# A change to a kernel

A Trainium2 kernel in raw Bass. Each change is traced through the code before it is run; then its result is given, and at the end why.

## The inputs

From the reference program:

~~~python
kernel_name = 'mk_perceiver_d2_seqx_r8_e969d4'
~~~

The reference program's inputs, by name, type and shape:

~~~text
x: float32 [16, 64, 256]
ctx_512: float32 [16, 128, 64]
L0_xattn_Wq: float32 [2048, 256]
L0_xattn_w_kc_q: float32 [16, 128, 192]
L0_xattn_w_kc_kv: float32 [16, 128, 64]
L0_xattn_W_qr: float32 [16, 192, 64]
L0_xattn_W_kr: float32 [16, 64, 64]
L0_xattn_Wo: float32 [256, 2048]
L0_attn_Wq: float32 [256, 256]
L0_attn_Wk: float32 [256, 256]
L0_attn_Wv: float32 [256, 256]
L0_attn_Wo: float32 [256, 256]
L0_ffn_SU_ug: float32 [256]
L0_ffn_SU_dp: float32 [1024]
L0_ffn_Wscale_ug: float32 [2048]
L0_ffn_Wscale_dp: float32 [256]
L0_ffn_W_up: float32 [1024, 256]
L0_ffn_W_gate: float32 [1024, 256]
L0_ffn_W_down: float32 [256, 1024]
L1_xattn_Wq: float32 [256, 256]
L1_xattn_Wkv_expand: float32 [512, 64]
L1_xattn_Wout: float32 [256, 256]
L1_attn_W_qkv: float32 [8192, 256]
L1_attn_W_z: float32 [4096, 256]
L1_attn_W_a: float32 [32, 256]
L1_attn_W_b: float32 [32, 256]
L1_attn_conv_w: float32 [8192, 4]
L1_attn_A_log: float32 [32]
L1_attn_dt_bias: float32 [32]
L1_attn_norm_w: float32 [128]
L1_attn_W_out: float32 [256, 4096]
L1_ffn_gate_w: float32 [32, 256]
L1_ffn_Wg: float32 [32, 96, 256]
L1_ffn_Wu: float32 [32, 96, 256]
L1_ffn_Wd: float32 [32, 256, 96]
~~~

## The kernel

This version passes the check below. Parts that the changes do not touch are left out, as marked.

~~~python
import numpy as np
import concourse.bass as bass
from concourse import mybir
from contextlib import ExitStack
F32 = mybir.dt.float32
ALU = mybir.AluOpType
ACT = mybir.ActivationFunctionType
AX = mybir.AxisListType
P = 128
B, S, D = 16, 64, 256
TILES = B * S // P
DC = D // P
L, DCTX = 128, 64
H0, K0, CQ, R0 = 16, 128, 192, 64
HQ = CQ // 2
NH, HD = 16, 16
PAIRS = NH // 2
INTER = 1024
IC = INTER // P
HK, HV, DK = 16, 32, 128
NE, TOPK, EI = 32, 8, 96
MC = NE * EI // P
MB = NE * EI // 512
LEVELS = 6
BIG = 1e30
def shape_constants():
# ... lines 27 to 54 left out
    sq, cq = rope(S, CQ)
    put("cosq", np.concatenate([cq[:, :HQ].T, cq[:, HQ:].T], axis=1))
    put("sinq", np.concatenate([sq[:, :HQ].T, sq[:, HQ:].T], axis=1))
    sk, ck = rope(L, DCTX)
    sk = sk * np.where(np.arange(DCTX) < DCTX // 2, -1.0, 1.0)
    put("cosk", ck)
    put("sink", sk)
# ... lines 62 to 70 stand in the diff
            return ctx.enter_context(nc.sbuf_tensor(name, shape, F32))
        def semaphores(ctx, names, phase=""):
            made = {n: nc.alloc_semaphore(phase + n) for n in names.split()}
            def retire():
                nc.clear_and_free_semaphores(list(made.values()))
                nc.all_engine_barrier()
            ctx.callback(retire)
            return made
        X = sb(root, "X", [P, TILES, D])
        con = sb(root, "con", [P, CONSTS.shape[1]])
        HT = sb(root, "HT", [P, DC, B * S])
        bn = sb(root, "bn", [P, 2, 6])
        mv = sb(root, "mv", [P, 2, 2])
        ve = sb(root, "ve", [P, 2, 1])
        rstd = sb(root, "rstd", [P, 2, 1])
        hn = sb(root, "hn", [P, 2, D])
        carrier = sb(root, "carrier", [P, 1])
        PS = root.enter_context(nc.psum_tensor("PS", [P, 8, 512], F32))
        def C(name, rows=P):
            o, n = CONST_AT[name]
            return con[0:rows, o:o + n]
        def over(ap, n):
            return ap.unsqueeze(1).broadcast_to([ap.shape[0], n, ap.shape[1]])
        def each(ap, n):
            return ap.unsqueeze(2).broadcast_to([ap.shape[0], ap.shape[1], n])
        def norm_stats(v, i, p, stats, n):
            v.bn_stats(bn[:, p, :], X[:, bass.ds(i * 2 + p, 1), :]).then_inc(stats, 1)
            v.wait_ge(stats, n * 4 + 1)
            v.memset(carrier[:, :], 0.0)
            v.bn_aggr(mv[:, p, :], bn[:, p, :]).then_inc(stats, 1)
            v.wait_ge(stats, n * 4 + 2)
            v.tensor_scalar(ve[:, p, :], mv[:, p, 1:2], 1e-5, None, ALU.add).then_inc(stats, 1)
        def norm_root(g, n, p, stats, rooted):
            g.wait_ge(stats, n * 4 + 3)
            g.tensor_tensor(rstd[:, p, :], ve[:, p, :], C("mhalf")[:, 0:1], ALU.pow).then_inc(rooted, 1)
        def norm_apply(v, i, p, stats, rooted, turned, n):
# ... lines 107 to 110 left out
        def norm_turn(pe, n, p, bank, stats, turned):
# ... lines 112 to 115 left out
        def hT_psum(bank):
            return PS[:, bank, 0:D].rearrange("p (c n) -> p c n", c=DC)
        mid = root.enter_context(ExitStack())
        kvr = sb(mid, "kvr", [P, B, DCTX])
        kvT = sb(mid, "kvT", [DCTX, B, L])
        cxT = sb(mid, "cxT", [DCTX, B, L])
        TTd = nc.dram_tensor("queries_scratch", (DCTX, B, H0, S), F32, kind="Internal").ap()
        W2 = sb(mid, "W2", [P, H0 // 2, D])
        with ExitStack() as ctx:
# ... lines 125 to 127 left out
            s = semaphores(ctx, "p0_in p0_x p0_kv p0_dve p0_stats0 p0_stats1 p0_root0 p0_root1 p0_turned0 p0_turned1 p0_hT0 p0_hT1")
            with nc.Block() as block:
                @block.sync
                def _(sp):
                    sp.dma_start(con[:, :], d["consts"]).then_inc(s["p0_x"], 16)
                    sp.dma_start(X[:, :, :], d["x"].rearrange("(n b) s c -> (b s) n c", b=2)).then_inc(s["p0_x"], 16)
                    sp.dma_start(cxT[:, :, :], d["ctxT"]).then_inc(s["p0_in"], 16)
# ... lines 135 to 138 left out
                def _(v):
# ... lines 140 to 146 left out
                    v.tensor_tensor(kvT[:, :, :], cxT[:, :, :], over(C("coskT", DCTX), B), ALU.mult).then_inc(s["p0_dve"], 1)
                    v.tensor_tensor(cxr[:, :, :], cxr[:, :, :], over(C("sinkT", DCTX), B), ALU.mult).then_inc(s["p0_dve"], 1)
                    v.tensor_tensor(kvr[:, :, :], cx[:, :, :], over(C("cosk"), B), ALU.mult).then_inc(s["p0_dve"], 1)
                    v.tensor_tensor(cr[:, :, :], cr[:, :, :], over(C("sink"), B), ALU.mult).then_inc(s["p0_dve"], 1)
                    v.wait_ge(s["p0_dve"], 2)
                    v.tensor_tensor(kvT[:, :, :], kvT[:, :, :], cxr[:, :, :], ALU.add).then_inc(s["p0_kv"], 1)
                    v.wait_ge(s["p0_dve"], 4)
                    v.tensor_tensor(kvr[:, :, :], kvr[:, :, :], cr[:, :, :], ALU.add).then_inc(s["p0_kv"], 1)
# ... lines 155 to 161 left out
                def _(pe):
                    for p in range(2):
                        pe.sem_inc(s[f"p0_turned{p}"], 1)
                    with pe.Fori(0, TILES // 2) as i:
                        for p in range(2):
                            pe.wait_ge(s[f"p0_hT{p}"], i + 1)
                            norm_turn(pe, i, p, p, s[f"p0_stats{p}"], s[f"p0_turned{p}"])
                @block.scalar
                def _(a):
                    for p in range(2):
                        a.sem_inc(s[f"p0_hT{p}"], 1)
                    with a.Fori(0, TILES // 2) as i:
# ... lines 174 to 183 stand in the diff
            cw = sb(ctx, "cw", [P, 2, DC, CQ])
            mw = sb(ctx, "mw", [HQ, 2, 2, DCTX])
            ra = sb(ctx, "ra", [HQ, 2, 512])
            rb = sb(ctx, "rb", [HQ, 2, 512])
            rc = sb(ctx, "rc", [HQ, 2, 512])
# ... lines 189 to 195 stand in the diff
                    def load(h, p):
                        sp.dma_start(wk[:, p, :], d["l0x_k"][bass.ds(h, 1), :, :].rearrange("a p n -> (a p) n")).then_inc(s[f"p1_w{p}"], 16)
                        sp.dma_start(wr[:, p, :], d["l0x_r"][bass.ds(h, 1), :, :].rearrange("a p n -> (a p) n")).then_inc(s[f"p1_w{p}"], 16)
# ... lines 199 to 204 stand in the diff
                            sp.dma_start(TTd[:, f * 8:(f + 1) * 8, bass.ds(h, 1), :].rearrange("p b a s -> p b (a s)"), tts[:, f, :].rearrange("p (b s) -> p b s", s=S)).then_inc(s[f"p1_st{f}"], 16)
                    with sp.Fori(0, H0 // 2 - 1) as i:
                        for p in range(2):
                            sp.wait_ge(s["p1_w2"], i * 2 + p + 1)
                            load(i * 2 + p + 2, p)
                            store(i * 2 + p)
                    for h in (H0 - 2, H0 - 1):
# ... lines 212 to 266 stand in the diff
                        return over(C(name, HQ)[:, c * S:(c + 1) * S], 512 // S)
                    def view(ap):
                        return ap.rearrange("p (b s) -> p b s", s=S)
                    with v.Fori(0, H0 // 2) as i:
                        for p in range(2):
                            h = i * 2 + p
                            for f in range(2):
                                prod, rope = s[f"p1_prod{f}"], s[f"p1_rope{f}"]
                                q0, q1 = view(PS[0:HQ, 2 + 2 * f, :]), view(PS[0:HQ, 3 + 2 * f, :])
                                v.wait_ge(s[f"p1_q{f}"], h + 1)
                                v.wait_ge(s[f"p1_t{f}"], h + 1)
# ... lines 278 to 280 left out
                                v.tensor_tensor(view(rd[:, f, :]), q0, table("sinq", 1), ALU.mult).then_inc(prod, 1)
                                v.wait_ge(prod, h * 4 + 2)
# ... lines 283 to 296 stand in the diff
                @block.sync
# ... lines 298 to 318 stand in the diff
        ctd = sb(ctx, "ctd", [DCTX, 2, 2, 2, S])
        hTd = sb(ctx, "hTd", [P, 2, DC, 2, 2, S])
        b1 = sb(ctx, "b1", [P, 2, 2048])
        b2 = sb(ctx, "b2", [P, 2, 2048])
        b3 = sb(ctx, "b3", [P, 2, 2048])
        hT = sb(ctx, "hT", [P, 2, DC, P])
        qT = sb(ctx, "qT", [P, 2, DC, P])
        oT = sb(ctx, "oT", [P, 2, DC, P])
# ... lines 327 to 333 stand in the diff
            return bass.ds(i * 2 + p, 1)
        def queries(p):
            return b1[0:DCTX, p, :].rearrange("p (b g n) -> p b g n", b=2, n=P)
        def probs0(p):
            return b2[:, p, :].rearrange("p (g l) -> p g l", l=L)
        def probsT0(p, b):
            return b1[:, p, b * 1024:(b + 1) * 1024].rearrange("p (g h s) -> p g h s", h=2, s=S)
        def ctxT(p):
            return b3[:, p, 0:1024].rearrange("p (g n) -> p g n", n=P)
        def keys(p, c, b):
            o = (c * 2 + b) * 512
            return b1[:, p, o:o + 512]
        def probs(p):
            return b2[:, p, 0:1024].rearrange("p (h s) -> p h s", s=S)
        def probsT(p):
            return b3[:, p, 0:1024].rearrange("p (g n) -> p g n", n=P)
        def banks(p, a, n):
            return PS[:, 4 * p + a:4 * p + a + n, :].rearrange("p k n -> p (k n)")
# ... lines 352 to 366 stand in the diff
                    sp.dma_start(kr[:, p, :, :], kvr[:, bass.ds(t * 2, 2), :]).then_inc(s[f"tt{p}"], 16)
# ... lines 368 to 374 stand in the diff
                    for p in range(2):
                        sp.wait_ge(s[f"aout{p}"], i * 2 + 2)
# ... lines 377 to 388 stand in the diff
                def turn(i, q, p):
                    norm_turn(pe, i * 4 + q, p, 4 * p, s[f"stats{p}"], s[f"turned{p}"])
                def attention(i, a, p):
                    n = i * 2 + a
                    wq, wo = (aw[:, :, 0:D], aw[:, :, 3 * D:4 * D]) if a == 0 else (xw[:, :, 0:D], xw[:, :, D:2 * D])
# ... lines 394 to 456 left out
                with pe.Fori(0, TURNS) as i:
# ... lines 458 to 491 left out
                    for p in range(2):
                        pe.wait_ge(s[f"fx{p}"], i + 1)
                        for c in range(DC):
                            pe.matmul(PS[:, 4 * p + 1, c * P:(c + 1) * P], C("had"), hT[:, p, 0, :], start=True, stop=False)
# ... lines 496 to 501 stand in the diff
                            for k in range(DC):
                                mm = pe.matmul(PS[:, 4 * p + m // 4, (m % 4) * P:(m % 4 + 1) * P], ug[:, k, m * P:(m + 1) * P],
                                               qT[:, p, k, :], start=(k == 0), stop=(k == DC - 1))
                        mm.then_inc(s[f"ug{p}"], 1)
                    for p in range(2):
                        pe.wait_ge(s[f"fy{p}"], i * 2 + 2)
                        for m in range(IC):
                            mm = pe.matmul(PS[:, 4 * p, 0:D], b3[:, p, m * P:(m + 1) * P], dn[:, m, :],
                                           start=(m == 0), stop=(m == IC - 1))
# ... lines 511 to 513 left out
                    narrow(i, 1)
                    for p in range(2):
                        turn(i, 3, p)
# ... lines 517 to 523 stand in the diff
                    n = i * 4 + q
                    a.wait_ge(s[f"turned{p}"], n + 2)
                    if q == 1:
                        for c in range(DC):
                            x = a.activation(hT[:, p, c, :], PS[:, 4 * p, c * P:(c + 1) * P], ACT.Copy, scale=su[:, c:c + 1])
                        x.then_inc(s[f"fx{p}"], 1)
                    elif q == 3:
                        a.activation(HT[:, :, bass.ds(i * 2 * P + p * P, P)], hT_psum(4 * p), ACT.Copy).then_inc(s[f"hT{p}"], 1)
                    else:
# ... lines 533 to 536 left out
                        a.activation(hT[:, p, :, :], hT_psum(4 * p), ACT.Copy).then_inc(s[f"hT{p}"], 1)
                def narrow(i, k):
                    n = i * 2 + k
                    for p in range(2):
                        a.wait_ge(s[f"qkv{p}"], n + 1)
                        a.activation(qT[:, p, :, :], PS[:, 4 * p + 2, 0:D].rearrange("p (c n) -> p c n", c=DC), ACT.Copy).then_inc(s[f"q{p}"], 1)
                        for h in range(2):
                            r = slice(64 * h, 64 * h + S)
                            a.activation(vb[r, p, :, h, :], PS[r, 4 * p + 1, :].rearrange("p (g h d) -> p g h d", h=2, d=HD)[:, :, h, :],
                                         ACT.Copy).then_inc(s[f"vv{p}"], 1)
# ... lines 547 to 549 left out
                    for p in range(2):
                        a.wait_ge(s[f"atp{p}"], n + 1)
                        a.activation(b3[:, p, 0:1024], banks(p, 0, 2), ACT.Copy).then_inc(s[f"apt{p}"], 1)
                    for p in range(2):
                        a.wait_ge(s[f"av{p}"], n + 1)
                        a.activation(oT[:, p, :, :], PS[:, 4 * p + 2, 0:D].rearrange("p (c n) -> p c n", c=DC), ACT.Copy).then_inc(s[f"ot{p}"], 1)
                with a.Fori(0, TURNS) as i:
# ... lines 557 to 559 left out
                    for p in range(2):
                        for b in range(2):
                            a.wait_ge(s[f"tp{p}"], i * 2 + b + 1)
                            a.activation(b1[:, p, b * 1024:(b + 1) * 1024], banks(p, 2 * b, 2), ACT.Copy).then_inc(s[f"pt{p}"], 1)
                    for p in range(2):
                        for b in range(2):
                            a.wait_ge(s[f"cx{p}"], i * 2 + b + 1)
                            a.activation(ctxT(p)[:, :, b * S:(b + 1) * S], PS[:, 4 * p + 2 * b, :].rearrange("p (g s) -> p g s", s=S),
                                         ACT.Copy).then_inc(s[f"ct{p}"], 1)
# ... lines 569 to 577 left out
                    for p in range(2):
                        a.wait_ge(s[f"ug{p}"], i + 1)
                        a.activation(b2[:, p, 0:1024], banks(p, 2, 2), ACT.Tanh, scale=0.5).then_inc(s[f"th{p}"], 1)
                    for p in range(2):
                        copy_hT(i, 2, p)
                    narrow(i, 1)
                    for p in range(2):
                        copy_hT(i, 3, p)
# ... lines 586 to 591 stand in the diff
                            norm_root(g, i * 4 + q, p, s[f"stats{p}"], s[f"root{p}"])
            @block.vector
# ... lines 594 to 601 stand in the diff
                        v.wait_ge(prep, k)
# ... lines 603 to 616 stand in the diff
                    v.reciprocal(rs[:, p, :], rs[:, p, :]).then_inc(sem, 1)
                    v.wait_ge(sem, n * 3 + 2)
                    v.tensor_tensor(x, x, each(rs[:, p, :], x.shape[2]), ALU.mult).then_inc(sem, 1)
                def residual(i, p, bank, ready, n, done):
                    v.wait_ge(ready, n)
                    v.tensor_tensor(X[:, tile(i, p), :], X[:, tile(i, p), :], PS[:, bank, 0:D].unsqueeze(1), ALU.add).then_inc(done, 1)
# ... lines 623 to 629 left out
                def narrow(i, a):
                    n = i * 2 + a
                    for p in range(2):
                        v.wait_ge(s[f"qkv{p}"], n + 1)
                        for c in range(DC):
                            for b in range(2):
                                o = D + c * P + b * S
                                v.tensor_tensor(keys(p, c, b).rearrange("p (h s) -> p h s", s=S),
                                                over(PS[:, 4 * p, o:o + S], 8), each(C("head"), S), ALU.mult).then_inc(s[f"kb{p}"], 1)
                    for p in range(2):
# ... lines 640 to 645 left out
                        v.tensor_reduce(mx[:, p, :], x, AX.X, ALU.max).then_inc(sem, 1)
                        v.wait_ge(sem, n * 3 + 2)
                        v.tensor_tensor(x, x, each(mx[:, p, :], S), ALU.subtract).then_inc(sem, 1)
# ... lines 649 to 653 left out
                with v.Fori(0, TURNS) as i:
                    for p in range(2):
                        v.wait_ge(s[f"sc{p}"], i + 1)
                        x, sem = banks(p, 0, 4).rearrange("p (g l) -> p g l", l=L), s[f"sm{p}"]
                        v.tensor_reduce(mx[:, p, :], x, AX.X, ALU.max).then_inc(sem, 1)
                        v.wait_ge(sem, i * 2 + 1)
                        v.tensor_tensor(probs0(p), x, each(mx[:, p, :], L), ALU.subtract).then_inc(sem, 1)
# ... lines 661 to 668 left out
                    for p in range(2):
                        v.wait_ge(s[f"th{p}"], i + 1)
                        v.scalar_tensor_tensor(b3[:, p, 0:1024], b2[:, p, 0:1024], 1.0, banks(p, 2, 2), ALU.add, ALU.mult).then_inc(s[f"fy{p}"], 1)
                        v.wait_ge(s[f"fy{p}"], i * 2 + 1)
                        v.tensor_tensor(b3[:, p, 0:1024], b3[:, p, 0:1024], banks(p, 0, 2), ALU.mult).then_inc(s[f"fy{p}"], 1)
# ... lines 674 to 678 left out
def phase3(nc, d, sb, semaphores, C, over, each, X, HT, PS, carrier):
    TK = B * S
    with ExitStack() as ctx:
        ga = sb(ctx, "ga", [P, TILES, 2 * HV])
        with ExitStack() as c2:
# ... lines 684 to 688 left out
            s = semaphores(c2, "ab_in ab_mm ab_v ab_a")
            av, bv = ab[:, :, 0:HV], ab[:, :, HV:2 * HV]
            ea, eb = e[:, :, 0:HV], e[:, :, HV:2 * HV]
            with nc.Block() as block:
                @block.sync
                def _(sp):
                    sp.dma_start(wab[:, :, :], d["gdn_ab"]).then_inc(s["ab_in"], 16)
                    sp.dma_start(al[:, :], d["gdn_al"].partition_broadcast(P)).then_inc(s["ab_in"], 16)
# ... lines 697 to 706 left out
                def _(v):
                    ps = PS[:, 0, :].rearrange("p (n h) -> p n h", n=TILES)
                    v.wait_ge(s["ab_mm"], 1)
                    v.tensor_tensor(av, ps[:, :, 0:HV], over(dtb[:, :], TILES), ALU.add).then_inc(s["ab_v"], 1)
# ... lines 711 to 763 left out
        s = semaphores(ctx, "win zin cin oin nin zz zt z2 pj tap conv th y sq ss kk gj gm dps e et ed nm rr rq av pd vt vc vs at ats "
# ... lines 765 to 773 left out
        def twice(ap):
            return ap.unsqueeze(2).broadcast_to([P, TILES, 2, S])
        def blocks(ap, b):
            return ap[64 * b:64 * b + S, :, 64 * b:64 * b + S]
        def bank(k):
# ... lines 779 to 785 stand in the diff
                def head(j):
                    return d["gdn_w"][bass.ds(j, 1), :, :].rearrange("a p n -> (a p) n")
# ... lines 788 to 1003 left out
            def _(a):
# ... lines 1005 to 1025 left out
                def split(dst, hv, b0, done):
                    for b in range(2):
                        a.activation(blocks(dst[:, hv, :, :], b),
                                     blocks(wide(b0).rearrange("p (n t) -> p n t", t=P), b), ACT.Copy).then_inc(done, 1)
# ... lines 1030 to 1164 left out
            def _(v):
# ... lines 1166 to 1200 left out
                def chain(j, beside):
# ... lines 1202 to 1206 left out
                    for k in range(1, LEVELS):
                        for hv in range(2):
                            v.wait_ge(s["x"], j * 10 + (k - 1) * 2 + hv + 1)
                            v.tensor_tensor(Xs[:, hv, :, :], bank(4 + hv), over(C(f"lvl{k}"), TILES), ALU.mult).then_inc(s["xs"], 1)
# ... lines 1211 to 1226 left out
                    for hv in range(2):
                        v.wait_ge(s["us"], j * 2 + hv + 1)
                        v.tensor_reduce(ms[:, hv, :], sq[:, hv, :].rearrange("p (n c) -> p n c", c=DK), AX.X, ALU.add).then_inc(s["ms"], 1)
# ... lines 1230 to 1237 left out
                    v.tensor_tensor(dl[:, 0, :, :], dl[:, 0, :, :], each(ms[:, 0, :], DK), ALU.mult).then_inc(s["og0"], 1)
# ... lines 1239 to 1262 left out
def phase4(nc, d, sb, semaphores, C, over, each, X, PS, carrier, norm_stats, norm_root, norm_apply, norm_turn, hT_psum):
    W = NE * EI
    with ExitStack() as ctx:
        wr = sb(ctx, "w_router", [P, DC, NE])
        wg = sb(ctx, "wg", [P, DC, W])
        wu = sb(ctx, "wu", [P, DC, W])
# ... lines 1269 to 1274 left out
        lm = sb(ctx, "lm", [P, 2, 1])
        top = sb(ctx, "top", [P, 2, TOPK])
# ... lines 1277 to 1289 stand in the diff
                for p in range(2):
                    pe.sem_inc(s[f"turned{p}"], 1)
                pe.wait_ge(s["wsm"], 16)
                with pe.Fori(0, TILES // 2) as i:
                    for p in range(2):
                        pe.wait_ge(s[f"res{p}"], i + 1)
                        norm_turn(pe, i, p, 4 * p, s[f"stats{p}"], s[f"turned{p}"])
                    for p in range(2):
                        pe.wait_ge(s[f"hT{p}"], i + 1)
# ... lines 1299 to 1308 stand in the diff
                                    mm = pe.matmul(PS[:, 4 * p + 2 * (m % 2) + o, :], hT[:, p, k, :], w[:, k, m * 512:(m + 1) * 512],
                                                   start=(k == 0), stop=(k == DC - 1))
                            mm.then_inc(s[f"gu{p}"], 1)
                    pe.wait_ge(s["wdn"], 16)
                    for p in range(2):
                        pe.wait_ge(s[f"y{p}"], (i + 1) * (2 * MB + 1) + 4)
                        for m in range(MB + 1):
                            if m < MB:
                                pe.wait_ge(s[f"aT{p}"], i * MB + m + 1)
# ... lines 1318 to 1321 left out
                            if m > 0:
                                pe.wait_ge(s[f"aT{p}"], i * MB + m + 2)
# ... lines 1324 to 1327 left out
                        mm.then_inc(s[f"dn{p}"], 1)
            @block.scalar
            def _(a):
                for p in range(2):
                    a.sem_inc(s[f"aT{p}"], 2)
                with a.Fori(0, TILES // 2) as i:
                    for p in range(2):
                        a.wait_ge(s[f"turned{p}"], i + 2)
                        a.activation(hT[:, p, :, :], hT_psum(4 * p), ACT.Copy).then_inc(s[f"hT{p}"], 1)
# ... lines 1337 to 1339 left out
                    for p in range(2):
                        for m in range(MB):
                            a.wait_ge(s[f"gu{p}"], i * MB + m + 1)
                            a.activation(th[:, p, m % 2, :], PS[:, 4 * p + 2 * (m % 2), :], ACT.Tanh, scale=0.5).then_inc(s[f"th{p}"], 1)
                    for p in range(2):
                        for m in range(MB):
                            a.wait_ge(s[f"ht{p}"], i * MB + m + 1)
                            a.activation(acT[:, p, m * 512:(m + 1) * 512], PS[:, 4 * p + m % 2, :], ACT.Copy).then_inc(s[f"aT{p}"], 1)
# ... lines 1348 to 1353 left out
            def _(v):
# ... lines 1355 to 1357 left out
                with v.Fori(0, TILES // 2) as i:
# ... lines 1359 to 1362 left out
                    for p in range(2):
                        rt = s[f"rt{p}"]
                        v.wait_ge(s[f"lgt{p}"], i + 1)
                        v.tensor_reduce(lm[:, p, :], PS[:, 4 * p + 3, 0:NE], AX.X, ALU.max).then_inc(rt, 1)
                        v.wait_ge(rt, i * 6 + 1)
                        v.tensor_scalar(lg[:, p, :], PS[:, 4 * p + 3, 0:NE], lm[:, p, :], None, ALU.subtract).then_inc(rt, 1)
                    for p in range(2):
# ... lines 1370 to 1376 left out
                        v.tensor_reduce(lm[:, p, :], top[:, p, :], AX.X, ALU.add).then_inc(rt, 1)
# ... lines 1378 to 1383 left out
                    for p in range(2):
                        yy = s[f"y{p}"]
                        y0 = i * (2 * MB + 1) + 4
                        for m in range(MB):
                            out = act[:, p, m * 512:(m + 1) * 512]
                            v.wait_ge(s[f"th{p}"], i * MB + m + 1)
# ... lines 1390 to 1392 left out
                        v.wait_ge(yy, y0 + 2 * MB)
                        x = act[:, p, :].rearrange("p (e i) -> p e i", i=EI)
                        v.tensor_tensor(x, x, each(rw[:, p, :], EI), ALU.mult).then_inc(yy, 1)
                    for p in range(2):
                        v.wait_ge(s[f"dn{p}"], i + 1)
                        t = bass.ds(i * 2 + p, 1)
                        v.tensor_tensor(X[:, t, :], X[:, t, :], PS[:, 4 * p + 2, 0:D].unsqueeze(1), ALU.add).then_inc(s[f"res{p}"], 1)
def layouts(i):
# ... lines 1401 to 1404 left out
    ctx = g["ctx_512"]
# ... lines 1406 to 1424 left out
    cw = g["L1_attn_conv_w"].reshape(-1, P, 4)
    wo = chunks(T(g["L1_attn_W_out"].T))
    packs = []
    for j in range(HK):
        blocks = (HK + j, j, 2 * HK + 2 * j, 2 * HK + 2 * j + 1)
        packs.append(np.concatenate(
            [np.concatenate([wqkv[:, :, b * P:(b + 1) * P] for b in blocks], axis=2).reshape(P, -1),
             wz[:, :, j * 2 * DK:(j + 1) * 2 * DK].reshape(P, -1),
             wo[:, 2 * j:2 * j + 2, :].reshape(P, -1)] + [cw[b] for b in blocks], axis=1))
# ... lines 1434 to 1437 left out
    n["moe_gate"] = chunks(T(g["L1_ffn_gate_w"].T))
    n["moe_g"] = chunks(T(g["L1_ffn_Wg"].reshape(-1, D).T))
# ... lines 1440 to 1446 stand in the diff
    nc = _bacc.Bacc("TRN2", target_bir_lowering=False, num_devices=1)
    arrays, args = {}, {}
    for name, a in layouts(inputs).items():
# ... lines 1450 to 1455 stand in the diff
~~~

## The check

Each version is built for the chip and then run in the instruction-level simulator with its race detector on. The run must end, and the outputs must be finite and agree with the reference within bounds. A version can fail by a data race, a semaphore race, a deadlock, NaN or inf, wrong values, a read of memory that it has not written, or a refusal by the build. The simulator fills memory that was never written with NaN and refuses most reads of bytes that still belong to an earlier tile.

## Change 1, to the kernel above

~~~diff
--- before.py
+++ after.py
@@ -62,9 +62,8 @@
     put("coskT", ck.T)
     put("sinkT", sk.T)
     return np.concatenate(cols, axis=1), at
-HEADS_RUN = HK
 CONSTS, CONST_AT = shape_constants()
-def build(nc, d, out, phases=5):
+def build(nc, d, out):
     root = ExitStack()
     with root:
         def sb(ctx, name, shape):
@@ -174,10 +173,13 @@
                         for p in range(2):
                             a.wait_ge(s[f"p0_turned{p}"], i + 2)
                             a.activation(HT[:, :, bass.ds(i * 2 * P + p * P, P)], hT_psum(p), ACT.Copy).then_inc(s[f"p0_hT{p}"], 1)
+        weights = (aw, xw, xkv, ug, dn, wsu, wsd, su, sud) = tuple(
+            sb(mid, name, shape) for name, shape in
+            (("aw", [P, DC, 4 * D]), ("xw", [P, DC, 2 * D]), ("xkv", [DCTX, 2 * D]), ("ug", [P, DC, 2 * INTER]), ("dn", [P, IC, D]),
+             ("wsu", [P, 2 * INTER]), ("wsd", [P, D]), ("su", [P, DC]), ("sud", [P, IC])))
         KW = D + CQ + DCTX + D
         RW = CQ + DCTX
-        if phases >= 1:
-          with ExitStack() as ctx:
+        with ExitStack() as ctx:
             wk = sb(ctx, "wk", [P, 2, KW])
             tts = sb(ctx, "tts", [DCTX, 2, 512])
             wr = sb(ctx, "wr", [R0, 2, RW])
@@ -189,7 +191,7 @@
             rd = sb(ctx, "rd", [HQ, 2, 512])
             r0 = sb(ctx, "r0", [HQ, 2, 512])
             r1 = sb(ctx, "r1", [HQ, 2, 512])
-            s = semaphores(ctx, "p1_w0 p1_w1 p1_c p1_mw p1_w2 p1_cs p1_ms p1_w2s p1_q0 p1_q1 p1_prod0 p1_prod1 p1_rope0 p1_rope1 p1_t0 p1_t1 p1_ts0 p1_ts1 p1_st0 p1_st1")
+            s = semaphores(ctx, "p1_w0 p1_w1 p1_c p1_mw p1_w2 p1_cs p1_ms p1_w2s p1_q0 p1_q1 p1_prod0 p1_prod1 p1_rope0 p1_rope1 p1_t0 p1_t1 p1_ts0 p1_ts1 p1_st0 p1_st1 p1_next")
             with nc.Block() as block:
                 @block.sync
                 def _(sp):
@@ -199,6 +201,15 @@
                     for p in range(2):
                         load(p, p)
                         sp.sem_inc(s[f"p1_st{p}"], 16)
+                    sp.dma_start(dn[:, :, :], d["ffn_dn"]).then_inc(s["p1_next"], 16)
+                    sp.dma_start(wsu[:, :], d["ffn_ws"].partition_broadcast(P)).then_inc(s["p1_next"], 16)
+                    sp.dma_start(ug[:, :, :], d["ffn_ug"]).then_inc(s["p1_next"], 16)
+                    sp.dma_start(wsd[:, :], d["ffn_wsd"].partition_broadcast(P)).then_inc(s["p1_next"], 16)
+                    sp.dma_start(su[:, :], d["ffn_su"]).then_inc(s["p1_next"], 16)
+                    sp.dma_start(sud[:, :], d["ffn_sud"]).then_inc(s["p1_next"], 16)
+                    sp.dma_start(aw[:, :, :], d["attn_w"]).then_inc(s["p1_next"], 16)
+                    sp.dma_start(xw[:, :, :], d["xattn_w"]).then_inc(s["p1_next"], 16)
+                    sp.dma_start(xkv[:, :], d["xattn_kv"]).then_inc(s["p1_next"], 16)
                     def store(h):
                         for f in range(2):
                             sp.wait_ge(s[f"p1_ts{f}"], h + 2)
@@ -212,55 +223,73 @@
                         store(h)
                     for f in range(2):
                         sp.wait_ge(s[f"p1_st{f}"], H0 * 16 + 16)
+                    sp.wait_ge(s["p1_next"], 9 * 16)
                 @block.tensor
                 def _(pe):
                     for f in range(2):
                         pe.sem_inc(s[f"p1_t{f}"], 1)
-                    with pe.Fori(0, H0 // 2) as i:
+                    def fold(i, p):
+                        pe.wait_ge(s[f"p1_w{p}"], i * 32 + 32)
+                        pe.wait_ge(s["p1_w2s"], i * 2 + p + 1)
+                        for c in range(DC):
+                            mm = pe.matmul(PS[:, 0, c * CQ:(c + 1) * CQ], wk[:, p, c * P:(c + 1) * P],
+                                           wk[:, p, D:D + CQ], start=True, stop=True)
+                        mm.then_inc(s["p1_c"], 1)
+                        for c in range(2):
+                            mm = pe.matmul(PS[0:HQ, 1, c * DCTX:(c + 1) * DCTX], wr[:, p, c * HQ:(c + 1) * HQ],
+                                           wr[:, p, CQ:RW], start=True, stop=True)
+                        mm.then_inc(s["p1_mw"], 1)
+                        pe.matmul(PS[64 * p:64 * p + DCTX, 1, P:P + D], wk[:, p, D + CQ:D + CQ + DCTX],
+                                  wk[:, p, D + CQ + DCTX:KW], start=True, stop=True).then_inc(s["p1_w2"], 1)
+                    def queries(i, p, last):
+                        h = i * 2 + p
+                        pe.wait_ge(s["p1_cs"], h + 1)
+                        for f in range(2):
+                            for c in range(2):
+                                for k in range(DC):
+                                    mm = pe.matmul(PS[0:HQ, 2 + 2 * f + c, :], cw[:, p, k, c * HQ:(c + 1) * HQ],
+                                                   HT[:, k, f * 512:(f + 1) * 512], start=(k == 0), stop=(k == DC - 1))
+                            mm.then_inc(s[f"p1_q{f}"], 1)
+                        pe.wait_ge(s["p1_ms"], h + 1)
+                        for f in range(2):
+                            pe.wait_ge(s[f"p1_rope{f}"], h * 2 + 2)
+                            pe.wait_ge(s[f"p1_ts{f}"], h + 1)
+                            pe.matmul(PS[0:DCTX, 6 + f, :], mw[:, p, 0, :], r0[:, f, :], start=True, stop=False)
+                            pe.matmul(PS[0:DCTX, 6 + f, :], mw[:, p, 1, :], r1[:, f, :], start=False, stop=True).then_inc(s[f"p1_t{f}"], 1)
+                            if f == 0 and not last:
+                                fold(i + p, 1 - p)
+                    fold(0, 0)
+                    with pe.Fori(0, H0 // 2 - 1) as i:
                         for p in range(2):
-                            h = i * 2 + p
-                            pe.wait_ge(s[f"p1_w{p}"], i * 32 + 32)
-                            pe.wait_ge(s["p1_w2s"], h + 1)
-                            for c in range(DC):
-                                mm = pe.matmul(PS[:, 0, c * CQ:(c + 1) * CQ], wk[:, p, c * P:(c + 1) * P],
-                                               wk[:, p, D:D + CQ], start=True, stop=True)
-                            mm.then_inc(s["p1_c"], 1)
-                            for c in range(2):
-                                mm = pe.matmul(PS[0:HQ, 1, c * DCTX:(c + 1) * DCTX], wr[:, p, c * HQ:(c + 1) * HQ],
-                                               wr[:, p, CQ:RW], start=True, stop=True)
-                            mm.then_inc(s["p1_mw"], 1)
-                            pe.matmul(PS[64 * p:64 * p + DCTX, 1, P:P + D], wk[:, p, D + CQ:D + CQ + DCTX],
-                                      wk[:, p, D + CQ + DCTX:KW], start=True, stop=True).then_inc(s["p1_w2"], 1)
-                            pe.wait_ge(s["p1_cs"], h + 1)
-                            for f in range(2):
-                                for c in range(2):
-                                    for k in range(DC):
-                                        mm = pe.matmul(PS[0:HQ, 2 + 2 * f + c, :], cw[:, p, k, c * HQ:(c + 1) * HQ],
-                                                       HT[:, k, f * 512:(f + 1) * 512], start=(k == 0), stop=(k == DC - 1))
-                                mm.then_inc(s[f"p1_q{f}"], 1)
-                            pe.wait_ge(s["p1_ms"], h + 1)
-                            for f in range(2):
-                                pe.wait_ge(s[f"p1_rope{f}"], h * 2 + 2)
-                                pe.wait_ge(s[f"p1_ts{f}"], h + 1)
-                                pe.matmul(PS[0:DCTX, 6 + f, :], mw[:, p, 0, :], r0[:, f, :], start=True, stop=False)
-                                pe.matmul(PS[0:DCTX, 6 + f, :], mw[:, p, 1, :], r1[:, f, :], start=False, stop=True).then_inc(s[f"p1_t{f}"], 1)
+                            queries(i, p, False)
+                    for p in range(2):
+                        queries(H0 // 2 - 1, p, p == 1)
                 @block.scalar
                 def _(a):
                     a.sem_inc(s["p1_w2s"], 1)
                     for f in range(2):
                         a.sem_inc(s[f"p1_ts{f}"], 1)
-                    with a.Fori(0, H0 // 2) as i:
+                    def folded(i, p):
+                        h = i * 2 + p
+                        a.wait_ge(s["p1_c"], h + 1)
+                        a.activation(cw[:, p, :, :], PS[:, 0, 0:DC * CQ].rearrange("p (c n) -> p c n", c=DC), ACT.Copy).then_inc(s["p1_cs"], 1)
+                        a.wait_ge(s["p1_w2"], h + 1)
+                        a.activation(mw[:, p, :, :], PS[0:HQ, 1, 0:2 * DCTX].rearrange("p (c n) -> p c n", c=2), ACT.Copy).then_inc(s["p1_ms"], 1)
+                        a.activation(W2[64 * p:64 * p + DCTX, bass.ds(i, 1), :], PS[64 * p:64 * p + DCTX, 1, P:P + D].unsqueeze(1), ACT.Copy).then_inc(s["p1_w2s"], 1)
+                    def queries(i, p, last):
+                        h = i * 2 + p
+                        for f in range(2):
+                            a.wait_ge(s[f"p1_t{f}"], h + 2)
+                            a.wait_ge(s[f"p1_st{f}"], h * 16 + 16)
+                            a.activation(tts[:, f, :], PS[0:DCTX, 6 + f, :], ACT.Copy).then_inc(s[f"p1_ts{f}"], 1)
+                            if f == 0 and not last:
+                                folded(i + p, 1 - p)
+                    folded(0, 0)
+                    with a.Fori(0, H0 // 2 - 1) as i:
                         for p in range(2):
-                            h = i * 2 + p
-                            a.wait_ge(s["p1_c"], h + 1)
-                            a.activation(cw[:, p, :, :], PS[:, 0, 0:DC * CQ].rearrange("p (c n) -> p c n", c=DC), ACT.Copy).then_inc(s["p1_cs"], 1)
-                            a.wait_ge(s["p1_w2"], h + 1)
-                            a.activation(mw[:, p, :, :], PS[0:HQ, 1, 0:2 * DCTX].rearrange("p (c n) -> p c n", c=2), ACT.Copy).then_inc(s["p1_ms"], 1)
-                            a.activation(W2[64 * p:64 * p + DCTX, bass.ds(i, 1), :], PS[64 * p:64 * p + DCTX, 1, P:P + D].unsqueeze(1), ACT.Copy).then_inc(s["p1_w2s"], 1)
-                            for f in range(2):
-                                a.wait_ge(s[f"p1_t{f}"], h + 2)
-                                a.wait_ge(s[f"p1_st{f}"], h * 16 + 16)
-                                a.activation(tts[:, f, :], PS[0:DCTX, 6 + f, :], ACT.Copy).then_inc(s[f"p1_ts{f}"], 1)
+                            queries(i, p, False)
+                    for p in range(2):
+                        queries(H0 // 2 - 1, p, p == 1)
                 @block.vector
                 def _(v):
                     def table(name, c):
@@ -283,14 +312,11 @@
                                 v.tensor_tensor(r0[:, f, :], ra[:, f, :], rb[:, f, :], ALU.subtract).then_inc(rope, 1)
                                 v.wait_ge(prod, h * 4 + 4)
                                 v.tensor_tensor(r1[:, f, :], rc[:, f, :], rd[:, f, :], ALU.add).then_inc(rope, 1)
-        if phases >= 2:
-            phase2(nc, d, sb, semaphores, C, over, each, X, HT, PS, carrier, bn, mv, ve, rstd, hn, kvr, kvT, cxT, TTd, W2,
-                   norm_stats, norm_root, norm_apply, norm_turn, hT_psum)
+        phase2(nc, d, sb, semaphores, C, over, each, X, HT, PS, carrier, bn, mv, ve, rstd, hn, kvr, kvT, cxT, TTd, W2, weights,
+               norm_stats, norm_root, norm_apply, norm_turn, hT_psum)
         mid.close()
-        if phases >= 3 and phases != 9:
-            phase3(nc, d, sb, semaphores, C, over, each, X, HT, PS, carrier)
-        if phases >= 4:
-            phase4(nc, d, sb, semaphores, C, over, each, X, PS, carrier, norm_stats, norm_root, norm_apply, norm_turn, hT_psum)
+        phase3(nc, d, sb, semaphores, C, over, each, X, HT, PS, carrier)
+        phase4(nc, d, sb, semaphores, C, over, each, X, PS, carrier, norm_stats, norm_root, norm_apply, norm_turn, hT_psum)
         with ExitStack() as ctx:
             s = semaphores(ctx, "stored")
             with nc.Block() as block:
@@ -298,21 +324,14 @@
                 def _(sp):
                     sp.dma_start(out.rearrange("(n b) s c -> (b s) n c", b=2), X[:, :, :]).then_inc(s["stored"], 16)
                     sp.wait_ge(s["stored"], 16)
-def phase2(nc, d, sb, semaphores, C, over, each, X, HT, PS, carrier, bn, mv, ve, rstd, hn, kvr, kvT, cxT, TTd, W2,
+def phase2(nc, d, sb, semaphores, C, over, each, X, HT, PS, carrier, bn, mv, ve, rstd, hn, kvr, kvT, cxT, TTd, W2, weights,
            norm_stats, norm_root, norm_apply, norm_turn, hT_psum):
     PER_P = ("tt sc sm ex nr tp pt cx ct out res "
              "qkv q vv kb asc asm aex anr atp apt av ot aout ares "
              "stats root turned hT "
              "fx fh fhs ug th fy fo fres")
     with ExitStack() as ctx:
-        aw = sb(ctx, "aw", [P, DC, 4 * D])
-        xw = sb(ctx, "xw", [P, DC, 2 * D])
-        xkv = sb(ctx, "xkv", [DCTX, 2 * D])
-        ug = sb(ctx, "ug", [P, DC, 2 * INTER])
-        dn = sb(ctx, "dn", [P, IC, D])
-        wsd = sb(ctx, "wsd", [P, D])
-        su = sb(ctx, "su", [P, DC])
-        sud = sb(ctx, "sud", [P, IC])
+        aw, xw, xkv, ug, dn, wsu, wsd, su, sud = weights
         kt = sb(ctx, "kt", [DCTX, 2, 2, L])
         kr = sb(ctx, "kr", [P, 2, 2, DCTX])
         ct = sb(ctx, "ct", [DCTX, 2, 2, S])
@@ -327,7 +346,7 @@
         vb = sb(ctx, "vb", [P, 2, 2 * PAIRS, 2, HD])
         mx = sb(ctx, "mx", [P, 2, 16])
         rs = sb(ctx, "rs", [P, 2, 16])
-        s = semaphores(ctx, "w_attn w_ffn ws_in f_prep f_pe f_act vzero "
+        s = semaphores(ctx, "f_prep f_scale f_pe f_act vzero "
                        + " ".join(f"{n}{p}" for n in PER_P.split() for p in range(2)), "p2_")
         TURNS = TILES // 2
         def tile(i, p):
@@ -352,15 +371,6 @@
         with nc.Block() as block:
             @block.sync
             def _(sp):
-                sp.dma_start(dn[:, :, :], d["ffn_dn"]).then_inc(s["w_ffn"], 16)
-                sp.dma_start(b2[:, 0, :], d["ffn_ws"].partition_broadcast(P)).then_inc(s["ws_in"], 16)
-                sp.dma_start(ug[:, :, :], d["ffn_ug"]).then_inc(s["ws_in"], 16)
-                sp.dma_start(wsd[:, :], d["ffn_wsd"].partition_broadcast(P)).then_inc(s["ws_in"], 16)
-                sp.dma_start(su[:, :], d["ffn_su"]).then_inc(s["ws_in"], 16)
-                sp.dma_start(sud[:, :], d["ffn_sud"]).then_inc(s["ws_in"], 16)
-                sp.dma_start(aw[:, :, :], d["attn_w"]).then_inc(s["w_attn"], 16)
-                sp.dma_start(xw[:, :, :], d["xattn_w"]).then_inc(s["w_attn"], 16)
-                sp.dma_start(xkv[:, :], d["xattn_kv"]).then_inc(s["w_attn"], 16)
                 def load(t, p):
                     sp.dma_start(b1[0:DCTX, p, :], TTd[:, bass.ds(t * 2, 2), :, :].rearrange("p b h s -> p (b h s)")).then_inc(s[f"tt{p}"], 16)
                     sp.dma_start(kt[:, p, :, :], kvT[:, bass.ds(t * 2, 2), :]).then_inc(s[f"tt{p}"], 16)
@@ -368,7 +378,6 @@
                     sp.dma_start(ct[:, p, :, :], cxT[:, bass.ds(t * 2, 2), 0:S]).then_inc(s[f"tt{p}"], 16)
                     for w in range(2):
                         sp.dma_start(ctd[:, p, :, w, :], cxT[:, bass.ds(t * 2, 2), 0:S]).then_inc(s[f"tt{p}"], 16)
-                sp.wait_ge(s["f_prep"], 13)
                 for p in range(2):
                     load(p, p)
                 with sp.Fori(0, TURNS - 1) as i:
@@ -377,12 +386,10 @@
                         load(i * 2 + p + 2, p)
             @block.tensor
             def _(pe):
-                pe.wait_ge(s["w_ffn"], 16)
                 for k in range(4):
                     mm = pe.matmul(PS[:, k, :], C("had"), dn[:, 2 * k:2 * k + 2, :], start=True, stop=True)
                 mm.then_inc(s["f_pe"], 1)
-                pe.wait_ge(s["w_attn"], 48)
-                pe.wait_ge(s["f_prep"], 14)
+                pe.wait_ge(s["f_act"], 1)
                 pe.wait_ge(s["vzero"], 1)
                 for p in range(2):
                     pe.sem_inc(s[f"turned{p}"], 1)
@@ -496,6 +503,7 @@
                             mm = pe.matmul(PS[:, 4 * p + 1, c * P:(c + 1) * P], C("nhad" if c else "had"), hT[:, p, 1, :],
                                            start=False, stop=True)
                         mm.then_inc(s[f"fh{p}"], 1)
+                    pe.wait_ge(s["f_scale"], 2)
                     for p in range(2):
                         pe.wait_ge(s[f"fhs{p}"], i + 1)
                         for m in range(2 * IC):
@@ -517,7 +525,7 @@
             @block.scalar
             def _(a):
                 a.wait_ge(s["f_pe"], 1)
-                a.activation(b1[:, 0, :], PS[:, 0:4, :].rearrange("p k n -> p (k n)"), ACT.Copy).then_inc(s["f_act"], 1)
+                a.activation(b2[:, 0, :], PS[:, 0:4, :].rearrange("p k n -> p (k n)"), ACT.Copy).then_inc(s["f_act"], 1)
                 for p in range(2):
                     a.sem_inc(s[f"hT{p}"], 1)
                 def copy_hT(i, q, p):
@@ -586,6 +594,12 @@
             @block.gpsimd
             def _(g):
                 g.memset(vb[:, :, :, :, :], 0.0).then_inc(s["vzero"], 1)
+                for k in range(DC):
+                    g.tensor_tensor(ug[:, k, :], ug[:, k, :], wsu[:, :], ALU.mult)
+                g.wait_ge(s["f_prep"], 7)
+                g.tensor_tensor(dn[:, :, :], dn[:, :, :], each(sud[:, :], D), ALU.mult).then_inc(s["f_scale"], 1)
+                g.wait_ge(s["f_scale"], 1)
+                g.tensor_tensor(dn[:, :, :], dn[:, :, :], over(wsd[:, :], IC), ALU.mult).then_inc(s["f_scale"], 1)
                 with g.Fori(0, TURNS) as i:
                     for q in range(4):
                         for p in range(2):
@@ -594,8 +608,8 @@
             def _(v):
                 prep = s["f_prep"]
                 v.wait_ge(s["f_act"], 1)
-                src, k = b1[:, 0, :], 0
-                for st, dst in ((1, b3[:, 0, :]), (2, b1[:, 1, :]), (4, dn[:, :, :].rearrange("p c n -> p (c n)"))):
+                src, k = b2[:, 0, :], 0
+                for st, dst in ((1, b3[:, 0, :]), (2, b2[:, 1, :]), (4, dn[:, :, :].rearrange("p c n -> p (c n)"))):
                     a0 = src.rearrange("p (g two n) -> p g two n", two=2, n=st * D)
                     o0 = dst.rearrange("p (g two n) -> p g two n", two=2, n=st * D)
                     if k:
@@ -603,14 +617,7 @@
                     v.tensor_tensor(o0[:, :, 0, :], a0[:, :, 0, :], a0[:, :, 1, :], ALU.add).then_inc(prep, 1)
                     v.tensor_tensor(o0[:, :, 1, :], a0[:, :, 0, :], a0[:, :, 1, :], ALU.subtract).then_inc(prep, 1)
                     src, k = dst, k + 2
-                v.wait_ge(s["ws_in"], 80)
-                for k in range(DC):
-                    v.tensor_tensor(ug[:, k, :], ug[:, k, :], b2[:, 0, :], ALU.mult)
                 v.tensor_scalar(sud[:, :], sud[:, :], INTER ** -0.5 / 2, None, ALU.mult).then_inc(prep, 1)
-                v.wait_ge(prep, 7)
-                v.tensor_tensor(dn[:, :, :], dn[:, :, :], each(sud[:, :], D), ALU.mult).then_inc(prep, 1)
-                v.wait_ge(prep, 8)
-                v.tensor_tensor(dn[:, :, :], dn[:, :, :], over(wsd[:, :], IC), ALU.mult).then_inc(prep, 6)
                 def softmax_tail(x, p, sem, n):
                     v.tensor_reduce(rs[:, p, :], x, AX.X, ALU.add).then_inc(sem, 1)
                     v.wait_ge(sem, n * 3 + 1)
@@ -779,7 +786,7 @@
             return PS[:, k, :].rearrange("p (n s) -> p n s", s=S)
         def flat(ap):
             return ap.rearrange("p n c -> p (n c)")
-        LAST = HEADS_RUN - 1
+        LAST = HK - 1
         with nc.Block() as block:
             @block.sync
             def _(sp):
@@ -1277,13 +1284,15 @@
         rep = sb(ctx, "rep", [P, 2, NE])
         rw = sb(ctx, "rw", [P, 2, NE])
         names = "stats root turned hT lgt le rt gu th y ht aT dn res"
-        s = semaphores(ctx, "wsm wup wdn " + " ".join(f"{n}{p}" for n in names.split() for p in range(2)), "p4_")
+        s = semaphores(ctx, "wsm wdn " + "".join(f"wup{m} " for m in range(MB)) + " ".join(f"{n}{p}" for n in names.split() for p in range(2)), "p4_")
         with nc.Block() as block:
             @block.sync
             def _(sp):
                 sp.dma_start(wr[:, :, :], d["moe_gate"]).then_inc(s["wsm"], 16)
-                sp.dma_start(wg[:, :, :], d["moe_g"]).then_inc(s["wup"], 16)
-                sp.dma_start(wu[:, :, :], d["moe_u"]).then_inc(s["wup"], 16)
+                for m in range(MB):
+                    b = slice(m * 512, (m + 1) * 512)
+                    sp.dma_start(wg[:, :, b], d["moe_g"][:, :, b]).then_inc(s[f"wup{m}"], 16)
+                    sp.dma_start(wu[:, :, b], d["moe_u"][:, :, b]).then_inc(s[f"wup{m}"], 16)
                 sp.dma_start(wd[:, :, :], d["moe_d"]).then_inc(s["wdn"], 16)
             @block.tensor
             def _(pe):
@@ -1299,10 +1308,10 @@
                         for k in range(DC):
                             mm = pe.matmul(PS[:, 4 * p + 3, 0:NE], hT[:, p, k, :], wr[:, k, :], start=(k == 0), stop=(k == DC - 1))
                         mm.then_inc(s[f"lgt{p}"], 1)
-                    pe.wait_ge(s["wup"], 32)
                     for p in range(2):
                         pe.wait_ge(s[f"rt{p}"], i * 6 + 2)
                         for m in range(MB):
+                            pe.wait_ge(s[f"wup{m}"], 32)
                             pe.wait_ge(s[f"y{p}"], i * (2 * MB + 1) + 2 * m + 2)
                             for w, o in ((wg, 0), (wu, 1)):
                                 for k in range(DC):
@@ -1440,7 +1449,6 @@
     n["moe_u"] = chunks(T(g["L1_ffn_Wu"].reshape(-1, D).T))
     n["moe_d"] = chunks(T(g["L1_ffn_Wd"].transpose(0, 2, 1).reshape(-1, D)))
     return {k: T(v) for k, v in n.items()}
-PHASES = 5
 def kernel(**inputs):
     import concourse.bacc as _bacc
     from concourse.bass_utils import run_bass_kernel_spmd as _run
@@ -1450,6 +1458,6 @@
         arrays[f"in_{name}"] = a
         args[name] = nc.dram_tensor(f"in_{name}", a.shape, mybir.dt.from_np(a.dtype), kind="ExternalInput").ap()
     out = nc.dram_tensor("out_x", (B, S, D), F32, kind="ExternalOutput").ap()
-    build(nc, args, out, PHASES)
+    build(nc, args, out)
     r = _run(nc, [arrays], core_ids=[0])
     return r.results[0]["out_x"]
~~~

### Trace

**Step 1. Hunks in order.**
- Head: `HEADS_RUN` and `phases` go.
- Before phase 1: nine weights, new `wsu` among them, allocated in `mid`.
- Phase 1 semaphores: `p1_next` added.
- Phase 1 sync: nine weight DMAs, each +16 on `p1_next`, with a wait for 144.
- Phase 1 tensor and scalar: loops split into `fold`/`folded` and `queries`, with head h+1 folded inside head h. Banks 0, 1, 2 to 5, 6, 7; `cw`, `mw`, `W2`, `tts`.
- Calls and signature: unconditional, `weights` passed on.
- Phase 2 names: `w_attn w_ffn ws_in` go, `f_scale` comes.
- Phase 2 sync: weight loads and the wait on `f_prep` 13 go.
- Phase 2 tensor: waits become `f_act` 1 and, before the up matmuls, `f_scale` 2.
- Phase 2 scalar and vector: scratch moves from `b1` to `b2`. GpSimd takes the `ug` and `dn` scaling.
- Phase 3: `LAST = HK - 1`. Phase 4: `wup` becomes six semaphores over column slices. Tail: `PHASES` goes.

**Step 2. Space.** Do the longer-lived weights fit? Weights: 8192+4096+2048+16384+8192+8192+1024+8+32 = 48168 bytes. Phase 1 adds 6144+4096+2048+3072+1024+24576 = 40960. Phase 2 adds about 69888, `mid` holds 28672, and root is about 18.5K plus `con`. Phase 2, the larger, is about 165K plus `con`, whose width is left out. It grew by only 8K for `wsu`. The Trainium skill's SBUF page gives about 208 KiB usable, which leaves over 40K for the constants. No build fault is seen here.

**Step 3. Weight DMAs in phase 1.** Could they land on bytes phase 0 still uses? The tensors are allocated after phase 0's `with` closes, and `retire` runs a barrier. Nine DMAs share one semaphore, but the only wait is for 9·16, the full count, so partial increments cannot satisfy it early. Phase 2 engines start behind the phase 1 barrier, which `sp` reaches only after that wait. `wsu` is written from `ffn_ws` with shape [128, 2048], the shape `b2[:, 0, :]` took before.

**Step 4. Head indices.** `fold(i + p, 1 - p)`: for p=0 it gives head 2i+1, for p=1 head 2i+2. `fold(0, 0)` gives head 0. Trips i=0 to 6 fold heads 1 to 14, then `queries(7, 0, False)` folds 15, and `queries(7, 1, True)` folds nothing. That makes sixteen folds, and the scalar side mirrors them. The wait `i * 32 + 32` with the passed i: head 2 waits `p1_w0` ≥ 64 and head 15 waits `p1_w1` ≥ 256, two DMAs for each of eight loads. These match.

**Step 5. Can phase 1 deadlock?**
- Head 0: `p1_w2s` is 1 by `sem_inc`, so PE folds. Scalar raises `p1_cs` to 1, `p1_ms` to 1 and `p1_w2s` to 2. PE does the q matmuls, then for f=0 waits `p1_rope0` 2 and `p1_ts0` 1, and raises `p1_t0` to 2.
- PE folds head 1: it needs `p1_w1` 32 and `p1_w2s` 2, both present. Scalar waits `p1_t0` 2 and `p1_st0` 16, copies, then runs `folded(0, 1)`. PE goes on to f=1 without needing that.
- Middle, head 7: PE folds head 8, which needs load(8). SP issues load(8) in its turn for head 6, after `store(5)`. That store needs `p1_ts1` ≥ 7, set by scalar's head 5. Nothing in head 5 needs load(8).
- Scalar at head h needs `p1_st` ≥ 16h+16, that is store(h-1), which needs `p1_w2` ≥ h only.
- Head 15: no fold, and the last stores run. No cycle exists.

**Step 6. Overwrites in phase 1.** Does `folded` for head h overwrite `cw[:, p]` while PE reads it for head h-2? Scalar waits `p1_c` ≥ h+1. PE issued that matmul after all matmuls of head h-2, and the TensorE page says matmuls complete in program order. The same covers `mw`: both T matmuls of h-2 precede the fold of h. In the other direction, `p1_cs` ≥ h+1 and `p1_ms` ≥ h+1 guard the reads.

Banks 0 and 1: `fold(h)` waits `p1_w2s` ≥ h+1, posted by scalar's last read of head h-1. Scalar reads bank 0 while PE writes bank 1, which are different banks, and reads bank 1 only after `p1_w2`. Banks 2 to 5 are rewritten after both `p1_rope` waits of the previous head, so vector has read them. Banks 6 and 7 are guarded by `p1_ts{f}` ≥ h+1. `wk` and `wr` are reloaded after `p1_w2` ≥ h+1, the fold's last matmul.

**Step 7. Removal of the `f_prep` 13 wait.** The SP queue now loads `b1`, `kt`, `kr`, `ct`, `ctd` at once. Does preparation still use `b1`? Scalar writes `b2[:, 0, :]`; vector goes `b2[:,0]` → `b3[:,0]` → `b2[:,1]` → `dn`. No `b1` remains. `TTd` was completed by the wait for 272 on `p1_st`.

**Step 8. Scratch against first-turn data.** `probs0` writes `b2` on vector itself, behind its own strict FIFO, and behind a wait on `sm` for a later vector instruction. Scalar's `ctxT` write to `b3` waits on `cx`, whose data chain runs through vector's softmax after preparation. PE takes banks 0 to 3 again after `f_act` 1, scalar's read of them. `vzero` is still waited for.

**Step 9. GpSimd scaling.** `f_prep` counts 2+2+2 for the butterflies and 1 for `sud`, which is 7, the awaited value. So `dn` and `sud` are complete. The first scaling raises `f_scale` to 1, which is awaited, and the second raises it to 2. Shapes: [128,8,256] from `sud` and `wsd`, and [128,2048] from `wsu`; all SBUF, with no PSUM operand.

The two `ug` instructions carry no increment. Are they covered by `f_scale` 2? The GPSIMD page warns that cores run on independently, but each core finishes its share of N before N+1, and an instruction completes only when all eight cores are done. So the later completion covers them. The two touch separate k slices, and each core stays on its own partitions. PE waits `f_scale` 2 before reading `ug`, and its `dn` reads in the loop come later. GpSimd reaches `norm_root` after this work, which needs only `f_pe` → `f_act` → `f_prep`, with no loop back.

**Step 10. Phase 4.** MB = 32·96/512 = 6. Slice m covers columns 512m to 512m+512, and PE reads exactly those after `wup{m}` ≥ 32, from two DMAs of 16. m=5 ends at 3072 = W. The name string gives `wup0` to `wup5`, distinct from the others. Later turns pass at once. The `LAST` value stays 15.

**Step 11. Weighing.** No fault was found. The riskiest new access is PE's read of `ug` scaled on GpSimd without its own increment, closed by `pe.wait_ge(s["f_scale"], 2)`. Next is the early load into `b1`, closed by the scratch move to `b2`. Left-out lines and the width of `con` leave a small doubt. The forecast is a pass.

Verdict before the run: it passes the check (chance of passing: 90 in 100).

### Result

The version passed the check.

## Why change 1 passed

A near version failed with a semaphore race:

~~~text
SemaphoreRace: PE (I-5060) waits for semaphore $101 p4_wup >= 32, which can be met by SP (I-4331) (incremented it to 16), SP (I-4332) (incremented it to 32) and also by SP (I-4339) (incremented it to 144), SP (I-4340) (incremented it to 160): on hardware the wait may pass after either.
~~~

From that version to this one:

~~~diff
--- before.py
+++ after.py
@@ -1285,5 +1285,5 @@
         rw = sb(ctx, "rw", [P, 2, NE])
         names = "stats root turned hT lgt le rt gu th y ht aT dn res"
-        s = semaphores(ctx, "wsm wup wdn " + " ".join(f"{n}{p}" for n in names.split() for p in range(2)), "p4_")
+        s = semaphores(ctx, "wsm wdn " + "".join(f"wup{m} " for m in range(MB)) + " ".join(f"{n}{p}" for n in names.split() for p in range(2)), "p4_")
         with nc.Block() as block:
             @block.sync
@@ -1292,6 +1292,6 @@
                 for m in range(MB):
                     b = slice(m * 512, (m + 1) * 512)
-                    sp.dma_start(wg[:, :, b], d["moe_g"][:, :, b]).then_inc(s["wup"], 16)
-                    sp.dma_start(wu[:, :, b], d["moe_u"][:, :, b]).then_inc(s["wup"], 16)
+                    sp.dma_start(wg[:, :, b], d["moe_g"][:, :, b]).then_inc(s[f"wup{m}"], 16)
+                    sp.dma_start(wu[:, :, b], d["moe_u"][:, :, b]).then_inc(s[f"wup{m}"], 16)
                 sp.dma_start(wd[:, :, :], d["moe_d"]).then_inc(s["wdn"], 16)
             @block.tensor
@@ -1312,5 +1312,5 @@
                         pe.wait_ge(s[f"rt{p}"], i * 6 + 2)
                         for m in range(MB):
-                            pe.wait_ge(s["wup"], (m + 1) * 32)
+                            pe.wait_ge(s[f"wup{m}"], 32)
                             pe.wait_ge(s[f"y{p}"], i * (2 * MB + 1) + 2 * m + 2)
                             for w, o in ((wg, 0), (wu, 1)):
~~~

Phase 4's gate and up weights arrive in `MB` = 6 column slices, two DMAs each, twelve in flight. The tensor engine starts slice m before the later slices need to have landed. What keeps this right is one semaphore per slice: `.then_inc(s[f"wup{m}"], 16)` on both DMAs and `pe.wait_ge(s[f"wup{m}"], 32)`. Each wait needs everything its semaphore can ever receive, so nothing else can meet it.

The near version put all twelve on `wup` and waited for `(m + 1) * 32`. Its message says `p4_wup >= 32` can be met by I-4331 and I-4332, but also by I-4339 and I-4340, the ninth and tenth DMAs (totals 144 and 160), which carry slice 4. The DMA page of the Trainium skill gives the rule. Each of up to 16 engines posts its own part of the 16, completion is not in issue order, and increments of a later DMA can fill the count of an earlier one. A matmul could then read a slice that has not landed.

The kernel before the change used one `wup` for two DMAs and waited for all 32, which was the full total. `p1_next` is safe in the same way: nine DMAs, one wait for 9 · 16 = 144.

The trace in hindsight. The forecast was right. Step 10 decided it: `wup{m}` receives two DMAs of 16 and is awaited at 32. It never asked what a shared counter would do. Step 3 did state that principle, for `p1_next`, and step 11 ranked `ug` and `b1` as the risks instead.

Step 5 is false in "which needs `p1_w2` ≥ h only". `store(h-1)` also waits `p1_ts{f}` ≥ h+1, which scalar's head h-1 has raised, so there is still no cycle.

Step 2 rested on the unprinted width of `con`; the pass settles that the build found space. The pass also settles, for the simulator, the doubt about the left-out lines. It does not settle the chip.

To carry over. When one large load is split into several DMAs so that a consumer can start early, check that each intermediate wait has its own semaphore and awaits that semaphore's full total, or that every increment it does not count is ordered after the wait or after the increments it counts; without such an order, one shared counter is sound only for a wait on all of the DMAs.
